# A change to a kernel

A Trainium2 kernel in raw Bass. Each change is traced through the code before it is run; then its result is given, and at the end why.

## The inputs

From the reference program:

~~~python
kernel_name = 'mk_vit_tower_d4_tok_img1024_r4_225faa'
~~~

The reference program's inputs, by name, type and shape:

~~~text
x: float32 [32, 3, 96, 96]
L0_tok_weight: float32 [256, 768]
L0_tok_class_token: float32 [1, 1, 256]
L0_tok_pos_embedding: float32 [1, 1, 256]
L0_attn_Wq: float32 [256, 256]
L0_attn_Wk: float32 [256, 256]
L0_attn_Wv: float32 [256, 256]
L0_attn_u: float32 [16, 16]
L0_attn_v: float32 [16, 16]
L0_attn_Wo: float32 [256, 256]
L0_attn_bo: float32 [256]
L0_ffn_w1: float32 [1024, 256]
L0_ffn_conv_w: float32 [1024, 1, 3]
L0_ffn_conv_b: float32 [1024]
L0_ffn_w2: float32 [256, 1024]
L1_attn_W1: float32 [256, 256]
L1_attn_b1: float32 [256]
L1_attn_W2: float32 [16, 256]
L1_attn_b2: float32 [16]
L1_attn_W3: float32 [16, 256]
L1_attn_b3: float32 [16]
L1_attn_A: float32 [256, 16]
L1_ffn_W1: float32 [4, 256, 1024]
L1_ffn_b1: float32 [4, 1024]
L1_ffn_W2: float32 [4, 1024, 256]
L1_ffn_b2: float32 [4, 256]
L1_ffn_Wu: float32 [256, 1]
L1_ffn_bu: float32 [1]
L2_attn_W_in: float32 [256, 1024]
L2_attn_conv_w: float32 [4, 1, 512]
L2_attn_conv_b: float32 [512]
L2_attn_W_x: float32 [512, 96]
L2_attn_W_dt: float32 [64, 512]
L2_attn_b_dt: float32 [512]
L2_attn_A_log: float32 [512, 16]
L2_attn_D: float32 [512]
L2_attn_W_out: float32 [512, 256]
L2_ffn_router_w: float32 [256, 16]
L2_ffn_gate_w: float32 [16, 256, 256]
L2_ffn_up_w: float32 [16, 256, 256]
L2_ffn_down_w: float32 [16, 256, 256]
L3_attn_w_ln1: float32 [256]
L3_attn_w_ln2: float32 [256]
L3_attn_W_qkvz: float32 [256, 3072]
L3_attn_W_ba: float32 [256, 16]
L3_attn_conv_w: float32 [2048, 4]
L3_attn_dt_bias: float32 [8]
L3_attn_A_log: float32 [8]
L3_attn_gate_norm_w: float32 [128]
L3_attn_W_out: float32 [1024, 256]
L3_attn_W_router: float32 [256, 8]
L3_attn_W_gate_e: float32 [8, 256, 128]
L3_attn_W_up_e: float32 [8, 256, 128]
L3_attn_W_down_e: float32 [8, 128, 256]
L3_ffn_w_ln1: float32 [256]
L3_ffn_Wq: float32 [256, 1024]
L3_ffn_Wkva: float32 [256, 64]
L3_ffn_Wkvb: float32 [32, 512]
L3_ffn_Wo: float32 [1024, 256]
L3_ffn_w_ln2: float32 [256]
L3_ffn_Wgate: float32 [256, 8]
L3_ffn_expert_bias: float32 [8]
L3_ffn_Wg: float32 [8, 256, 128]
L3_ffn_Wu: float32 [8, 256, 128]
L3_ffn_Wd: float32 [8, 128, 256]
L3_ffn_sWg: float32 [1, 256, 128]
L3_ffn_sWu: float32 [1, 256, 128]
L3_ffn_sWd: float32 [1, 128, 256]
~~~

## The kernel

This version passes the check below. Parts that the changes do not touch are left out, as marked.

~~~python
import math
from contextlib import ExitStack
import concourse.bass as bass
import numpy as np
from concourse import mybir
ALU = mybir.AluOpType
ACT = mybir.ActivationFunctionType
F32 = mybir.dt.float32
F32R = mybir.dt.float32r
BF16 = mybir.dt.bfloat16
U32 = mybir.dt.uint32
X = mybir.AxisListType.X
P = 128
B, S, D = 32, 37, 256
G = 3
TT = G * S
NT = 11
T = NT * TT
KC = D // P
NCH = 3
CH = T // NCH
BANK = 512
ROUND = 12582912.0
def sems(nc, stack, names):
    made = {n: nc.alloc_semaphore(n) for n in names.split()}
    for sem in made.values():
        nc.gpsimd.nop().then_inc(sem, 1)
    nc.all_engine_barrier()
    stack.callback(lambda: nc.clear_and_free_semaphores(list(made.values())))
    return made
def bufs(nc, stack):
    def sb(name, shape, dt=F32):
        return stack.enter_context(nc.sbuf_tensor(name, shape, dt))
# ... lines 34 to 36 left out
def chain(eng, sem, at=0):
# ... lines 38 to 44 left out
def flat2(ap):
    return ap.rearrange("p a d -> p (a d)")
def span(i, n):
    return slice(i * n, (i + 1) * n) if isinstance(i, int) else bass.ds(i * n if n > 1 else i, n)
def norm_transpose(nc, name, h, xT, ident, eps, center, w_dram=None, w_plus=0.0, x_tok=None, turn=True,
                   loads=()):
    with ExitStack() as stack:
        sb, ps = bufs(nc, stack)
# ... lines 53 to 138 left out
        def _(act):
# ... lines 140 to 152 left out
            for g, (a, b) in enumerate(groups):
                act.wait_ge(s["turned"], KC * g + 3)
                nc.scalar.activation(xT[:, 1, a * TT:b * TT], pt[:, NCH + g, 0:(b - a) * TT], ACT.Copy,
                                     scale=w[:, 1:2] if w_dram is not None else 1.0).then_inc(s["done"], 1)
def stage_tok(nc, d, h, ident):
    DIN = 768
    NK = DIN // P
    with ExitStack() as stack:
        sb, ps = bufs(nc, stack)
# ... lines 162 to 173 left out
        add = sb("tok_addend", [TT, NT, D])
# ... lines 175 to 200 left out
        def _(act):
# ... lines 202 to 211 left out
            def scaled(i):
                nc.scalar.activation(flat2(x[:, span(i, 1), :]), flat2(x[:, span(i, 1), :]), ACT.Copy,
                                     scale=r[:, span(i, 1)]).then_inc(s["tok_xr"], 1)
# ... lines 215 to 239 left out
        def _(pe):
# ... lines 241 to 244 left out
            def turn(i):
                pe.wait_ge(s["tok_q_ready"], i + 2)
                pe.wait_ge(s["tok_qT"], i + 1)
                one = flat2(qb[:, span(i, 1), :])
# ... lines 249 to 252 left out
            def product(i):
                pe.wait_ge(s["tok_qT"], i + 2)
                pe.wait_ge(s["tok_hdone"], i + 1)
                one = flat2(qT[:, span(i, 1), :])
# ... lines 257 to 266 left out
        def _(dve):
# ... lines 268 to 291 left out
            def rounded(i):
                dve.wait_ge(s["tok_xr"], i + 2)
                one = flat2(x[:, span(i, 1), :])
# ... lines 295 to 297 left out
            def add(i):
                dve.wait_ge(s["tok_mm"], i + 2)
                ht = flat2(h[:, span(i, 1), :])
                nc.vector.scalar_tensor_tensor(ht, po[0:TT, 0:D], inv[:, span(i, 1)], ht, ALU.mult, ALU.add
                                               ).then_inc(s["tok_hdone"], 1)
# ... lines 303 to 310 left out
def stage_attn0(nc, d, h, xT, ident):
    H, HG = 16, 8
    QG = 4
    NB = H // QG
    W = QG * S
    PG = (H + G - 1) // G
    with ExitStack() as stack:
        sb, ps = bufs(nc, stack)
# ... lines 319 to 357 left out
        def _(pe):
# ... lines 359 to 420 left out
            def project(i):
                pe.wait_ge(s["a_oT"], i + 2)
                for g in range(PG):
                    m = min(G, H - G * g) * 16
                    last = nc.tensor.matmul(psT[0:TT, 1, 0:D], oT[0:m, g, :], wo[0:m, g, :],
                                            start=(g == 0), stop=(g == PG - 1))
                last.then_inc(s["a_out_mm"], 1)
# ... lines 428 to 439 left out
        def _(act):
# ... lines 441 to 446 left out
            with act.Fori(0, NT) as i:
                act.wait_ge(s["a_max"], i + 2)
                act.wait_ge(s["a_turned"], i + 1)
                nc.scalar.activation(e[:, :, :], m1[:, :, :, :].rearrange("p b h j -> p (b h) j"), ACT.Exp,
                                     scale=0.25).then_inc(s["a_exp"], 1)
# ... lines 452 to 454 left out
                nc.scalar.activation(pT[:, 4, :], psT[0:TT, 1, 0:TT], ACT.Copy).then_inc(s["a_v2"], 1)
                nc.scalar.activation(pT[0:S, 5, :], psT[0:S, 1, TT:2 * TT], ACT.Copy).then_inc(s["a_v2"], 1)
# ... lines 457 to 461 left out
                nc.scalar.activation(oT[0:16, 5, :], psT[0:16, 1, TT:2 * TT], ACT.Copy).then_inc(s["a_oT"], 1)
# ... lines 463 to 486 left out
        def _(dve):
            dve.wait_ge(s["a_zero"], 2)
            n = 0
            for w in range(2):
                for c in range(KC):
                    for t in range(NCH):
                        dve.wait_ge(s["a_qk_mm"], n + 2)
                        src = psS[:, n % 4, 0:CH]
                        at = slice(t * CH, (t + 1) * CH)
# ... lines 496 to 504 left out
            def rotate(i):
# ... lines 506 to 511 left out
                for m in range(2):
                    at = bass.ds(i * TT + m, TT)
# ... lines 514 to 520 left out
            def softmax(i):
                dve.wait_ge(s["a_scores"], i + 2)
                dve.wait_ge(s["a_exp"], i + 1)
                part = [psS[0:TT, :, m * W:(m + 1) * W].rearrange("p b (h j) -> p b h j", j=S) for m in range(3)]
# ... lines 525 to 553 left out
            def add(i):
                dve.wait_ge(s["a_out_mm"], i + 2)
                link(nc.vector.tensor_tensor(tmp[:, :], psT[0:TT, 1, 0:D], bo[:, :], ALU.add))
                ht = h[:, i, :] if isinstance(i, int) else flat2(h[:, bass.ds(i, 1), :])
                nc.vector.tensor_tensor(ht, ht, tmp[:, :], ALU.add).then_inc(s["a_hdone"], 1)
# ... lines 559 to 607 left out
def stage_ffn0(nc, d, h, xT, ident):
# ... lines 609 to 611 left out
    with ExitStack() as stack:
        sb, ps = bufs(nc, stack)
# ... lines 614 to 620 left out
        s = sems(nc, stack, "f_v f_v2 f_v3 f_ones f_wsum f_wtot f_wq f_xq f_turned f_qT f_diag f_bc_mm f_bc "
# ... lines 622 to 636 left out
        bc = sb("f_bcb", [P, T])
# ... lines 638 to 651 left out
        def _(act):
# ... lines 653 to 664 left out
            def first_tap(c, u):
                act.wait_ge(s["f_hp"], 3 * c + 4)
                act.wait_ge(s["f_silu"], c)
                nc.scalar.activation(acc[u][:, :, :], hp[u][:, :, 0:S], ACT.Identity, scale=flat2(cw[:, span(c, 1), 0:1]),
                                     bias=cb[:, span(c, 1)]).then_inc(s["f_conv1"], 1)
# ... lines 670 to 741 left out
        def _(dve):
# ... lines 743 to 789 left out
            def largest(c):
                dve.wait_ge(s["f_silu"], c + 2)
                dve.wait_ge(s["f_amax"], c + 1)
                one = flat2(act1[:, span(c, 1), :])
                link2(nc.vector.scalar_tensor_tensor(amax[:, :], one, -1.0, amax[:, :], ALU.mult, ALU.max))
                nc.vector.tensor_tensor(amax[:, :], one, amax[:, :], ALU.max).then_inc(s["f_amax"], 1)
# ... lines 796 to 822 left out
            for g, (a, b) in enumerate(groups):
                nc.vector.tensor_copy(bc[:, a * TT:b * TT], pm[:, g, 0:(b - a) * TT]).then_inc(s["f_bc2"], 1)
            def add(g):
                for n in range(*groups[g]):
                    dve.wait_ge(s["f_out_mm"], n + 2)
                    nc.vector.scalar_tensor_tensor(h[:, n, :], pm[0:TT, n % NCH, 0:D], inv[:, n:n + 1], h[:, n, :],
                                                   ALU.mult, ALU.add).then_inc(s["f_hdone"], 1)
            for g, (a, b) in enumerate(groups):
                part = act1[:, :, a * TT:b * TT]
# ... lines 832 to 852 left out
def projected(nc, name, xT, layer, dst):
    w, bias, n = layer
    with ExitStack() as stack:
        _, ps = bufs(nc, stack)
        s = sems(nc, stack, f"{name}_mm {name}_done")
# ... lines 858 to 882 left out
def stage_gate1(nc, d, h, xT, ident):
    N = 16
    W = D + 2 * N
    with ExitStack() as stack:
        sb, ps = bufs(nc, stack)
# ... lines 888 to 892 left out
        s = sems(nc, stack, "g_v g_abs g_exp g_ln")
# ... lines 894 to 896 left out
        bc = sb("g_bc", [TT, NT, N])
# ... lines 898 to 900 left out
        def _(act):
            nc.scalar.activation(e[:, :, :], pre[:, :, 0:D], ACT.Abs).then_inc(s["g_abs"], 1)
            act.wait_ge(s["g_abs"], 2)
            nc.scalar.activation(e[:, :, :], e[:, :, :], ACT.Exp, scale=-1.0).then_inc(s["g_exp"], 1)
# ... lines 905 to 921 left out
def split_x(nc, name, xT, xh, xl):
    with ExitStack() as stack:
        s = sems(nc, stack, f"{name}_high {name}_low")
        block = stack.enter_context(nc.Block())
        @block.scalar
        def _(act):
            for k in range(KC):
                nc.scalar.activation(xh[:, k, :], xT[:, k, :], ACT.Copy).then_inc(s[f"{name}_high"], 1)
# ... lines 930 to 938 left out
def experts(nc, name, w_dram, w0, gates, xh, xl, h, E, U, FC, gated, up_bias=None):
    I = FC * P
    NU = 2 if gated else 1
    UPW = NU * KC * I
# ... lines 943 to 947 left out
    LAG = 1 if FC > 2 else 2
    RB = min(2, (U + 1) // 2)
    with ExitStack() as stack:
        sb, ps = bufs(nc, stack)
# ... lines 952 to 954 left out
        made = sems(nc, stack, " ".join(f"{name}_{k}" for k in names))
# ... lines 956 to 959 left out
        HW = (LAG + 1) * 4 * TT if LAG == 1 else T
# ... lines 961 to 971 left out
        units = [(u, g) for u in range(U) for g in range(3)]
# ... lines 973 to 982 left out
        def slot(t, u, g):
            bank, half = divmod(t - GROUPS[g][0], 2)
            return po[0:TT, (u * 3 + g) % 2 * 2 + bank, half * D:(half + 1) * D]
# ... lines 986 to 1009 left out
        def _(pe):
            def up(i, u, g):
                lo, hi = GROUPS[g]
                N = (hi - lo) * TT
# ... lines 1014 to 1018 left out
                for f in range(FC):
                    n = g * FC + f
                    pe.wait_ge(s["prod"], e * UP + n + 1)
                    for m in range(NU):
                        dst = pu[:, (n + u * UP) % 2, m, 0:N]
                        for k in range(KC):
                            at = (m * KC + k) * I + f * P
# ... lines 1026 to 1031 left out
            def down(i, u, g):
# ... lines 1033 to 1035 left out
                for t in range(lo, hi):
# ... lines 1037 to 1043 left out
                    for f in range(FC):
                        at = UPW + f * D
# ... lines 1046 to 1071 left out
        def _(act):
            def weights(i, u):
# ... lines 1074 to 1076 left out
                nc.scalar.activation(wh[u][:, :], w[r][:, :], ACT.Copy).then_inc(s[f"wh{r}"], 1)
            def main(i, u, n):
                g, f = divmod(n, FC)
                lo, hi = GROUPS[g]
                N = (hi - lo) * TT
# ... lines 1082 to 1085 left out
                if gated:
                    nc.scalar.activation(sg[:, n % NS, 0:N], src, ACT.Silu).then_inc(s["act"], 1)
# ... lines 1088 to 1090 left out
            def high(i, u, n):
# ... lines 1092 to 1095 left out
                at = hid_at(u, g)
# ... lines 1097 to 1117 left out
        def _(dve):
# ... lines 1119 to 1125 left out
            def add(i, u, g):
                lo, hi = GROUPS[g]
                e = i * U + u
                dve.wait_ge(s["acc"], e * NT + hi)
                for t in range(lo, hi):
                    if (t - lo) % 2 == 0:
                        dve.wait_ge(s["down_mm"], e * NT + min(t + 2, hi) + 1)
                    nc.vector.scalar_tensor_tensor(h[:, t, :], slot(t, u, g), flat2(gates[:, t:t + 1, span(e, 1)]),
                                                   h[:, t, :], ALU.mult, ALU.add).then_inc(s["acc"], 1)
                if g == 2:
                    nc.vector.nop().then_inc(s[f"used{u}"], 1)
            def unit(i, u, g, before):
                lo, hi = GROUPS[g]
                N = (hi - lo) * TT
                for f in range(FC):
                    n = g * FC + f
                    m = (i * U + u) * UP + n
                    if gated:
                        dve.wait_ge(s["act"], m + 2)
                        nc.vector.tensor_tensor(sg[:, n % NS, 0:N], sg[:, n % NS, 0:N],
                                                pu[:, (n + u * UP) % 2, 1, 0:N], ALU.mult).then_inc(s["prod"], 1)
# ... lines 1147 to 1149 left out
                    at = slice(hid_at(u, g), hid_at(u, g) + N)
# ... lines 1151 to 1154 left out
            def turn(i):
                for j, (u, g) in enumerate(units):
                    nxt = ahead(units, i, j, LAG)
# ... lines 1158 to 1164 left out
            if L:
                with dve.Fori(0, L) as i:
                    turn(i)
            turn(L)
def stage_ffn1(nc, d, h, xT, ident):
    E = 4
    with ExitStack() as stack:
        sb, ps = bufs(nc, stack)
# ... lines 1173 to 1180 left out
        with ExitStack() as inner:
            sb2, _ = bufs(nc, inner)
            s = sems(nc, inner, "e_u e_v")
# ... lines 1184 to 1217 left out
    b2 = np.zeros((4, P, D), np.float32)
    b2[:, 0] = i["L1_ffn_b2"]
    o["e_w"] = np.concatenate([up_cols(i["L1_ffn_W1"]), up_cols(i["L1_ffn_W2"]), b2], 2)
    o["e_b1"] = i["L1_ffn_b1"].reshape(4 * 8, P).T
def up_cols(w):
    e, k, n = w.shape
    return w.reshape(e, k // P, P, n).transpose(0, 2, 1, 3).reshape(e, P, -1)
def stage_scan(nc, d, h, xT, ident):
    DI, R, N, K = 512, 64, 16, 4
    C = DI // P
    SP = S + K - 1
    NB = (B + 1) // NCH
    W = C * CH
    with ExitStack() as stack:
        sb, ps = bufs(nc, stack)
        xc = sb("s_xc", [P, NCH, C, CH])
        res = sb("s_res", [P, NCH, C, CH])
# ... lines 1235 to 1247 stand in the diff
            norm_transpose(nc, "sn", h, xT, ident, 1e-5, True, loads=[
                (w_in[:, :, :], d["s_w_in"]), (w_x[:, :, :], d["s_w_x"]), (w_dt[:, :], d["s_w_dt"]),
                (cw[:, :, :], d["s_cw"]), (cb[:, :], d["s_cb"]), (b_dt[:, :], d["s_b_dt"]),
                (a[:, :, :], d["s_a"]), (dd[:, :], d["s_d"])])
            s = sems(nc, inner, "s_edge s_u s_log s_px_mm s_x s_tap0 s_taps s_xc_done s_res_done s_dbl_mm s_dbl s_dt_mm "
                                "s_dt s_e s_ln s_v s_a_exp s_bc_out s_dve")
            xp = [sb2(f"s_xp{n}", [P, B + 1, SP]) for n in range(2)]
            acc = [sb2(f"s_acc{n}", [P, B + 1, S]) for n in range(2)]
            e = sb2("s_eb", [P, NCH, C, CH])
            ln = sb2("s_lnb", [P, NCH, C, CH])
            pp = ps2("s_pp", [P, 6, BANK])
            block = inner.enter_context(nc.Block())
            @block.sync
            def _(sp):
                sp.wait_ge(s["s_dbl"], NCH + 1)
                for t in range(NCH):
                    for m in range(2):
                        sp.dma_start(bc_dram[t, :, m, :], xdbl[R + m * N:R + (m + 1) * N, t * CH:(t + 1) * CH]
# ... lines 1266 to 1268 left out
            def _(pe):
# ... lines 1270 to 1280 left out
                for t in range(NCH):
                    for c in range(C):
                        last = nc.tensor.matmul(pp[0:R + 2 * N, t, 0:CH], w_x[:, c, :], xc[:, t, c, :],
                                                start=(c == 0), stop=(c == C - 1))
                    last.then_inc(s["s_dbl_mm"], 1)
                for n in range(C * NCH):
# ... lines 1287 to 1290 left out
                    nc.tensor.matmul(pp[:, 3 + n % 3, 0:CH], w_dt[:, c * P:(c + 1) * P], xdbl[0:R, t * CH:(t + 1) * CH],
                                     start=True, stop=True).then_inc(s["s_dt_mm"], 1)
            @block.scalar
            def _(act):
                nc.scalar.activation(a[:, :, :], a[:, :, :], ACT.Exp).then_inc(s["s_a_exp"], 1)
                def first_tap(c):
# ... lines 1297 to 1299 left out
                    nc.scalar.activation(acc[c % 2][:, :, :], xp[c % 2][:, :, 0:S], ACT.Identity, scale=cw[:, c, 0:1],
                                         bias=cb[:, c:c + 1]).then_inc(s["s_tap0"], 1)
                first_tap(0)
                for c in range(C):
# ... lines 1304 to 1306 left out
                    nc.scalar.activation(xc[:, :, c, :], acc[c % 2][:, :, :].rearrange("p (t b) j -> p t (b j)", t=NCH),
                                         ACT.Silu).then_inc(s["s_xc_done"], 1)
                for n in range(C * NCH):
                    c, t = divmod(n, NCH)
                    act.wait_ge(s["s_px_mm"], C * NCH + n + 2)
                    nc.scalar.activation(res[:, t, c, :], pp[:, (C * NCH + n) % 6, 0:CH], ACT.Silu
                                         ).then_inc(s["s_res_done"], 1)
                for t in range(NCH):
                    act.wait_ge(s["s_dbl_mm"], t + 2)
                    nc.scalar.activation(xdbl[:, t * CH:(t + 1) * CH], pp[0:R + 2 * N, t, 0:CH], ACT.Copy
                                         ).then_inc(s["s_dbl"], 1)
                for t in range(NCH):
                    act.wait_ge(s["s_dt"], C * (t + 1) + 1)
                    nc.scalar.activation(e[:, t, :, :], delta[:, t, :, :], ACT.Abs).then_inc(s["s_e"], 1)
                for t in range(NCH):
                    act.wait_ge(s["s_e"], NCH + t + 1)
                    nc.scalar.activation(e[:, t, :, :], e[:, t, :, :], ACT.Exp, scale=-1.0).then_inc(s["s_e"], 1)
# ... lines 1324 to 1326 left out
            def _(pool):
                for n in range(2):
                    nc.gpsimd.memset(xp[n][:, :, :], 0.0).then_inc(s["s_edge"], 1)
                for t in range(NCH):
                    pool.wait_ge(s["s_u"], t + 2)
                    lf, ef = (flat2(x[:, t, :, :]) for x in (ln, e))
                    nc.gpsimd.tensor_tensor(lf, lf, ef, ALU.subtract).then_inc(s["s_log"], 1)
            @block.vector
            def _(dve):
# ... lines 1336 to 1363 left out
                for n in range(C * NCH):
                    t, c = divmod(n, C)
                    dve.wait_ge(s["s_dt_mm"], n + 2)
                    nc.vector.tensor_scalar(delta[:, t, c, :], pp[:, 3 + n % 3, 0:CH], b_dt[:, c:c + 1], None, ALU.add
                                            ).then_inc(s["s_dt"], 1)
                tmp = flat2(acc[0][:, :, :])
                def corrected(t):
                    dve.wait_ge(s["s_ln"], t + 2)
                    for c in range(C):
                        one, ef = tmp[:, c % 3 * CH:(c % 3 + 1) * CH], e[:, t, c, :]
                        link(nc.vector.tensor_scalar(one, ef, 1.0, None, ALU.add))
                        last = nc.vector.scalar_tensor_tensor(ef, one, -1.0, ef, ALU.add, ALU.subtract)
                    last.then_inc(s["s_u"], 1)
                    dve.wait_ge(s["s_u"], t + 2)
                def softplus(t):
                    dve.wait_ge(s["s_log"], t + 2)
                    df, lf = flat2(delta[:, t, :, :]), flat2(ln[:, t, :, :])
                    link(nc.vector.scalar_tensor_tensor(df, df, 0.0, lf, ALU.max, ALU.add))
                for t in range(NCH):
                    corrected(t)
                    if t:
                        softplus(t - 1)
# ... lines 1386 to 1524 stand in the diff
    o["s_w_dt"] = i["L2_attn_W_dt"]
    o["s_cw"] = i["L2_attn_conv_w"].reshape(4, 4, P).transpose(2, 1, 0)
    o["s_cb"] = i["L2_attn_conv_b"].reshape(4, P).T
    o["s_b_dt"] = i["L2_attn_b_dt"].reshape(4, P).T
    o["s_a"] = i["L2_attn_A_log"].reshape(4, P, 16).transpose(1, 2, 0)
    o["s_d"] = i["L2_attn_D"].reshape(4, P).T
    o["s_w_out"] = cols(i["L2_attn_W_out"], 4)
def router(sb, name, w_dram, bias_dram, iota_dram, E):
    layer, loads = linear(sb, name, w_dram, E, bias_dram)
    iota = sb(f"{name}_iota", [TT, E])
    return layer, iota, loads + [(iota[:, :], iota_dram)]
def top2_gates(nc, name, logits, gates, iota, ident, E, capacity=None):
    with ExitStack() as stack:
        sb, ps = bufs(nc, stack)
        made = sems(nc, stack, " ".join(f"{name}_{k}" for k in "v max exp hot turned cum back m8 idx".split()))
        s = {k[len(name) + 1:]: x for k, x in made.items()}
# ... lines 1541 to 1548 left out
        one = sb(f"{name}_one", [2 * E, T])
        pt = ps(f"{name}_pt", [P, NCH, BANK])
        pb = ps(f"{name}_pb", [P, BANK])
        block = stack.enter_context(nc.Block())
        @block.scalar
        def _(act):
            act.wait_ge(s["max"], 2)
            nc.scalar.activation(p[:, :, :], p[:, :, :], ACT.Exp).then_inc(s["exp"], 1)
        @block.tensor
        def _(pe):
            if capacity is not None:
                pe.wait_ge(s["hot"], 2)
                for g, (a, b) in enumerate(GROUPS):
# ... lines 1562 to 1571 left out
        def _(dve):
            link = chain(dve, s["v"])
            wide = [TT, NT, E]
            link(nc.vector.tensor_reduce(mx[:, :], logits[:, :, :], X, ALU.max))
            nc.vector.tensor_tensor(p[:, :, :], logits[:, :, :], mx[:, :].unsqueeze(2).broadcast_to(wide),
# ... lines 1577 to 1580 left out
            link(nc.vector.tensor_tensor(p[:, :, :], p[:, :, :], mx[:, :].unsqueeze(2).broadcast_to(wide), ALU.mult))
# ... lines 1582 to 1590 left out
            for k in range(2):
                last = nc.vector.tensor_tensor(hot[:, :, k, :], pick[:, :, k:k + 1].broadcast_to(wide),
                                               iota[:, :].unsqueeze(1).broadcast_to(wide), ALU.is_equal)
            if capacity is None:
                link(last)
                link(nc.vector.tensor_tensor(mx[:, :].unsqueeze(2), m8[:, :, 0:1], m8[:, :, 1:2], ALU.add))
                link(nc.vector.reciprocal(mx[:, :], mx[:, :]))
                link(nc.vector.tensor_tensor(pick[:, :, :], m8[:, :, 0:2],
                                             mx[:, :].unsqueeze(2).broadcast_to([TT, NT, 2]), ALU.mult))
                w = pick
            else:
                last.then_inc(s["hot"], 1)
                link(nc.vector.memset(one[:, :], 1.0))
# ... lines 1604 to 1620 left out
def stage_moe2(nc, d, h, xT, ident):
    E = 16
    capacity = max(1, math.ceil(B * S * 2 / E * 1.25))
    with ExitStack() as stack:
        sb, _ = bufs(nc, stack)
# ... lines 1626 to 1640 left out
def stage_delta(nc, d, h, xT, ident):
    HK, HV, DK, K = 4, 8, 128, 4
# ... lines 1643 to 1646 left out
    with ExitStack() as stack:
        sb, ps = bufs(nc, stack)
# ... lines 1649 to 1658 left out
        with ExitStack() as inner:
            sb2, ps2 = bufs(nc, inner)
            s = sems(nc, inner, "dc_in dc_edge dc_v dc_v2 dc_beta dc_e dc_ln dc_al "
# ... lines 1662 to 1695 left out
            def _(act):
                act.wait_ge(s["dc_in"], 33)
                nc.scalar.activation(al[:, :], al[:, :], ACT.Exp).then_inc(s["dc_al"], 1)
                nc.scalar.activation(e[:, :, :], ba[:, :, HV:], ACT.Abs).then_inc(s["dc_e"], 1)
                act.wait_ge(s["dc_e"], 2)
                nc.scalar.activation(e[:, :, :], e[:, :, :], ACT.Exp, scale=-1.0).then_inc(s["dc_e"], 1)
# ... lines 1702 to 1705 left out
                def first_tap(i, u):
# ... lines 1707 to 1713 left out
                    nc.scalar.activation(acc[u][:, :, :], xp[u][:, :, 0:S], ACT.Copy,
                                         scale=flat2(cw[:, span(2 * i + u, 1), 0:1])).then_inc(v[f"dc_tap{u}"], 1)
# ... lines 1716 to 1753 left out
        with ExitStack() as inner:
            sb2, ps2 = bufs(nc, inner)
            s = sems(nc, inner, "dl_in dl_sq dl_sum dl_ss dl_root dl_r dl_bc_mm dl_bc dl_v")
# ... lines 1757 to 1770 left out
            def _(act):
                for c in range(8):
                    nc.scalar.activation(sq[:, c, :], mix[:, c, :], ACT.Square).then_inc(s["dl_sq"], 1)
                for t in range(NCH):
                    at = slice(t * CH, (t + 1) * CH)
                    act.wait_ge(s["dl_ss"], t + 2)
                    nc.scalar.activation(root[:, at], ss[:, at], ACT.Sqrt).then_inc(s["dl_root"], 1)
# ... lines 1778 to 1795 left out
            def _(dve):
# ... lines 1797 to 1801 left out
                def inverse_root(t):
                    at = slice(t * CH, (t + 1) * CH)
# ... lines 1804 to 1808 left out
                    nc.vector.tensor_tensor(r[:, at], r[:, at], root[:, at], ALU.mult).then_inc(s["dl_r"], 1)
                def scale(t):
                    for c in range(8):
                        n = 8 * t + c
                        dve.wait_ge(s["dl_bc_mm"], n + 2)
                        at = mix[:, c, t * CH:(t + 1) * CH]
                        nc.vector.tensor_tensor(at, at, pb[:, n % 4, 0:CH], ALU.mult).then_inc(s["dl_bc"], 1)
# ... lines 1816 to 1820 left out
        with ExitStack() as inner:
            sb2, ps2 = bufs(nc, inner)
            s = sems(nc, inner, "da_in da_gm da_ks da_dec_mm da_kk_mm da_exp da_kept da_v da_out da_p")
# ... lines 1824 to 1831 left out
            wide = [TT, HV, TT]
            @block.sync
            def _(sp):
                sp.dma_start(m[:, :, :], d["d_masks"]).then_inc(s["da_in"], 16)
                with sp.Fori(0, NT) as i:
                    sp.wait_ge(s["da_kept"], i + 2)
                    for q in range(G):
                        at = slice(q * S, (q + 1) * S)
# ... lines 1840 to 1875 left out
            def _(act):
                with act.Fori(0, NT) as i:
# ... lines 1878 to 1881 left out
                    for n in (1, 0):
                        act.wait_ge(s["da_p" if n == 0 else "da_kept"], i + 1)
                        nc.scalar.activation(ex[:, n, :, :].rearrange("p (o h) x -> p o (h x)", o=2),
                                             pd[0:TT, 2 * n:2 * n + 2, 0:W2], ACT.Exp).then_inc(s["da_exp"], 1)
            @block.vector
            def _(dve):
                dve.wait_ge(s["da_in"], 17)
                V = 4
                with dve.Fori(0, NT) as i:
# ... lines 1891 to 1898 left out
                    one = ex[:, 1, :, :].rearrange("p (c r) x -> p c r x", r=2)
# ... lines 1900 to 1912 left out
        with ExitStack() as inner:
            sb2, ps2 = bufs(nc, inner)
            s = sems(nc, inner, "di_in di_zero di_v di_out")
            NG = B * HV // P
# ... lines 1917 to 1934 left out
            def _(dve):
# ... lines 1936 to 1939 left out
                for i in range(1, S):
                    half = i // 2 if i >= 16 else 0
                    blocks = [(0, half or i, 0), (half, i, half)][:2 if half else 1]
                    at, ones = 0, []
                    for lo, hi, j in blocks:
                        n = NG * (hi - lo) * (i - j)
                        one = pr[:, at:at + n].rearrange("p (g c j) -> p g c j", g=NG, c=hi - lo)
# ... lines 1947 to 1956 left out
        with ExitStack() as inner:
            sb2, ps2 = bufs(nc, inner)
            s = sems(nc, inner, "do_in do_zero do_t do_vs do_ps do_xs do_v_mm do_vb do_u_mm do_u do_o_mm do_z_mm "
# ... lines 1960 to 1977 left out
            wide = [TT, HV, DK]
# ... lines 1979 to 1981 left out
            def _(sp):
# ... lines 1983 to 1986 left out
                with sp.Fori(0, NT) as i:
                    sp.wait_ge(s["do_u_mm"], i + 1)
                    for q in range(G):
                        at = slice(q * S, (q + 1) * S)
# ... lines 1991 to 1993 left out
            def _(pool):
                nc.gpsimd.memset(tm[:, :, :], 0.0).then_inc(s["do_zero"], 1)
                pool.wait_ge(s["do_half"], 2)
                def stage_v(i):
                    pool.wait_ge(s["do_v_mm"], i + 1)
                    nc.gpsimd.tensor_copy(vs[:, :, :], mix[:, 2 * HK:CV, span(i, TT)]).then_inc(s["do_vs"], 1)
                def stage_x(i):
                    pool.wait_ge(s["do_z_mm"], i + 1)
                    nc.gpsimd.tensor_copy(xs[:, :, :], xT[:, :, span(i, TT)]).then_inc(s["do_xs"], 1)
# ... lines 2003 to 2019 left out
            def _(pe):
# ... lines 2021 to 2044 left out
                def outputs(i):
                    pe.wait_ge(s["do_u"], i + 2)
                    pe.wait_ge(s["do_ps"], i + 2)
                    pe.wait_ge(s["do_core"], i + 1)
                    for c in range(HV):
                        last = nc.tensor.matmul(po[0:TT, c // 4, (c % 4) * DK:(c % 4 + 1) * DK], pm[:, c, :],
                                                ub[:, c, :], start=True, stop=True)
                    last.then_inc(s["do_o_mm"], 1)
# ... lines 2053 to 2059 left out
                def project(i, ahead):
                    pe.wait_ge(s["do_c"], i + 2)
                    pe.wait_ge(s["do_z"], i + ahead + 2)
                    for c in range(HV):
                        last = nc.tensor.matmul(pz[0:TT, 0, 0:D], cT[:, c, :], wo[:, c, :], start=(c == 0),
                                                stop=(c == HV - 1))
                    last.then_inc(s["do_out_mm"], 1)
# ... lines 2067 to 2080 left out
            def _(act):
# ... lines 2082 to 2085 left out
                def copy_u(i):
                    act.wait_ge(s["do_u_mm"], i + 2)
                    act.wait_ge(s["do_o_mm"], i + 1)
                    nc.scalar.activation(ub[:, :, :], heads(pu), ACT.Copy).then_inc(s["do_u"], 1)
# ... lines 2090 to 2133 left out
                def add(i):
                    dve.wait_ge(s["do_out_mm"], i + 2)
                    ht = flat2(h[:, span(i, 1), :])
                    nc.vector.tensor_tensor(ht, ht, pz[0:TT, 0, 0:D], ALU.add).then_inc(s["do_h"], 1)
# ... lines 2138 to 2150 left out
def stage_moe3(nc, d, h, xT, ident):
    with ExitStack() as stack:
        sb, ps = bufs(nc, stack)
        E = 8
# ... lines 2155 to 2164 left out
def layout_delta(i, o):
# ... lines 2166 to 2177 left out
    scale = np.where(np.arange(8) < 4, P ** -0.5, 1.0)
# ... lines 2179 to 2187 left out
def stage_mla(nc, d, h, xT, ident):
    H, HD, NOPE = 16, 64, 32
    C = H * HD // P
    with ExitStack() as stack:
        sb, ps = bufs(nc, stack)
# ... lines 2193 to 2196 left out
        with ExitStack() as inner:
            sb2, ps2 = bufs(nc, inner)
# ... lines 2199 to 2206 left out
            s = sems(nc, inner, "lp_mm lp_raw lp_sw_mm lp_rot lp_v lp_k_mm lp_k lp_done")
# ... lines 2208 to 2244 left out
            def _(act):
                for n, (_, m, _, _) in enumerate(jobs):
# ... lines 2247 to 2249 left out
                    nc.scalar.activation(raw[n % 2][0:m, :].rearrange("p (t n) -> p t n", t=NCH), pp[0:m, :, 0:CH],
                                         ACT.Copy).then_inc(s["lp_raw"], 1)
                for c in range(C):
                    act.wait_ge(s["lp_k_mm"], c + 2)
                    nc.scalar.activation(kT[:, c, :].rearrange("p (t n) -> p t n", t=NCH),
                                         (pp, pw)[c % 2][:, :, 0:CH], ACT.Copy).then_inc(s["lp_k"], 1)
            @block.vector
            def _(dve):
                link = chain(dve, s["lp_v"])
                for n, (_, m, _, dst) in enumerate(jobs):
                    one = dst if n else dst[:, :]
# ... lines 2261 to 2271 left out
                    nc.vector.tensor_tensor(one, one, sw[0:m, :], ALU.add).then_inc(s["lp_rot"], 1)
                    dve.wait_ge(s["lp_rot"], n + 2)
        with ExitStack() as inner:
            sb2, ps2 = bufs(nc, inner)
            s = sems(nc, inner, "la_in la_zero la_qs la_kx la_lat la_s_mm la_sc la_max la_exp la_sum la_turned la_pT "
# ... lines 2277 to 2304 left out
            def _(pool):
                nc.gpsimd.memset(kx[:, :, :, :], 0.0).then_inc(s["la_zero"], 1)
                with pool.Fori(0, NT) as i:
                    pool.wait_ge(s["la_s_mm"], i + 1)
                    nc.gpsimd.tensor_copy(qs[:, :, :], q[:, :, bass.ds(i * TT, TT)]).then_inc(s["la_qs"], 1)
# ... lines 2310 to 2312 left out
            def _(act):
                act.wait_ge(s["la_zero"], 2)
                def keys(i):
                    act.wait_ge(s["la_s_mm"], i + 1)
                    for n in range(2):
                        at = slice(n * HD, (n + 1) * HD)
# ... lines 2319 to 2361 left out
            def _(pe):
# ... lines 2363 to 2413 left out
                def project(i):
                    pe.wait_ge(s["la_oT"], i + 2)
                    for n in range(NQ):
                        last = nc.tensor.matmul(psT[0:TT, 1, 0:D], oT[:, n, :], wo[:, n, :], start=(n == 0),
                                                stop=(n == NQ - 1))
                    last.then_inc(s["la_out_mm"], 1)
# ... lines 2420 to 2439 left out
            def _(dve):
# ... lines 2441 to 2452 left out
                def add(i):
                    dve.wait_ge(s["la_out_mm"], i + 2)
                    ht = flat2(h[:, span(i, 1), :])
                    nc.vector.tensor_tensor(ht, ht, psT[0:TT, 1, 0:D], ALU.add).then_inc(s["la_h"], 1)
                def scale(i):
# ... lines 2458 to 2485 left out
def stage_moe4(nc, d, h, xT, ident):
    with ExitStack() as stack:
        sb, ps = bufs(nc, stack)
        E = 8
# ... lines 2490 to 2495 left out
        one = sb("l_one", [TT, NT, 1])
# ... lines 2497 to 2565 left out
    add = np.zeros((B + 1, S, D), f)
# ... lines 2567 to 2575 left out
        sb, _ = bufs(nc, stack)
        h = sb("h", [TT, NT, D])
        xT = sb("xT", [P, KC, T + 1])
        ident = sb("ident", [P, P])
# ... lines 2580 to 2622 left out
~~~

## The check

Each version is built for the chip and then run in the instruction-level simulator with its race detector on. The run must end, and the outputs must be finite and agree with the reference within bounds. A version can fail by a data race, a semaphore race, a deadlock, NaN or inf, wrong values, a read of memory that it has not written, or a refusal by the build. The simulator fills memory that was never written with NaN and refuses most reads of bytes that still belong to an earlier tile. The race detector takes semaphore waits and drains, with what follows from them, as order. Queue order serves between TensorE's matmuls and transposes, except in the row-tile case below; on another engine it does not order a compute instruction's write after an earlier compute instruction's read, whatever the distance. It also counts as data races, when nothing orders them, two engines on one PSUM bank and 32-partition quadrant, reads included; two matmuls from different row tiles of one tiling mode into one bank and quadrant; and two Pool instructions in which different Q7 cores both read or both write the same 16 partitions, the cores being counted from each operand's start partition. A wait on an engine's compute instruction covers its earlier compute instructions. Most reads of SBUF or PSUM bytes last written under another tensor's name are refused, padding included.

## Change 1, to the kernel above

~~~diff
--- before.py
+++ after.py
@@ -1235,13 +1235,13 @@
         delta = sb("s_delta", [P, NCH, C, CH])
         a = sb("s_a", [P, N, C])
         dd = sb("s_d", [P, C])
-        xdbl = sb("s_xdbl", [R + 2 * N, T])
         bc_dram = nc.dram_tensor("s_bc", (NCH, N, 2, CH), F32, kind="Internal").ap()
         with ExitStack() as inner:
             sb2, ps2 = bufs(nc, inner)
             w_in = sb2("s_w_in", [P, KC, 2 * DI])
             w_x = sb2("s_w_x", [P, C, R + 2 * N])
             w_dt = sb2("s_w_dt", [R, DI])
+            xdbl = sb2("s_xdbl", [R + 2 * N, T])
             cw = sb2("s_cw", [P, C, K])
             cb = sb2("s_cb", [P, C])
             b_dt = sb2("s_b_dt", [P, C])
@@ -1386,139 +1386,171 @@
                 softplus(NCH - 1)
         with ExitStack() as inner:
             sb2, ps2 = bufs(nc, inner)
-            NBC = 4
-            s = sems(nc, inner, "c_du c_exp c_start c_zero c_y_mm c_y c_ym c_w c_out_mm c_out " +
-                     " ".join(f"c_da{u} c_dbu{u} c_scan{u} c_yt{u} c_sum{u}" for u in range(2)) +
-                     "".join(f" c_bc{b}" for b in range(NBC)))
-            v = s
+            HC, YB, DB = 2, 6, 4
+            HW = HC * CH
+            units = [(t, c) for t in range(NCH) for c in range(0, C, HC)]
+            K2 = len(units) * N
+            on_pool = [n % 8 in (2, 5, 7) for n in range(N)]
+            at = [(u, n) for u in range(len(units)) for n in range(N)]
+            pooled = [0]
+            for _, n in at:
+                pooled.append(pooled[-1] + on_pool[n])
+            s = sems(nc, inner, "c_du c_dg c_w c_zero c_exp c_da c_dbu c_scan c_vec c_pool c_sum c_ym c_out_mm c_out "
+                     + " ".join(f"c_bc{n}" for n in range(N)))
             du = sb2("c_dub", [P, NCH, C, CH])
-            bc = [sb2(f"c_bcb{b}", [P, 2, CH]) for b in range(NBC)]
-            da = [sb2(f"c_dab{u}", [P, W]) for u in range(2)]
-            dbu = [sb2(f"c_dbub{b}", [P, W]) for b in range(NBC)]
-            st = [sb2(f"c_st{u}", [P, W]) for u in range(2)]
-            zero = sb2("c_zerob", [P, CH], BF16)
+            bc = [sb2(f"c_bcb{n}", [P, 2, CH]) for n in range(N)]
+            dbu = [sb2(f"c_dbub{b}", [P, HW]) for b in range(DB)]
+            st = [sb2(f"c_st{b}", [P, HW]) for b in range(YB)]
+            dg = sb2("c_dgb", [P, C, P])
+            zero = sb2("c_zerob", [P, HW // S])
             w_out = sb2("c_w_out", [P, C, D])
             ycol = sb2("c_ycol", [P, C, T])
-            pc = ps2("c_pc", [P, C, BANK])
+            da = [ps2(f"c_da{u}", [P, 2 * BANK]) for u in range(2)]
+            pc = ps2("c_pc", [P, HC, BANK])
             po = ps2("c_po", [P, 2, BANK])
             block = inner.enter_context(nc.Block())
             done = [(t * CH) // TT for t in range(NCH + 1)]
             def slot(t, n):
                 bank, half = divmod(n - done[t], 2)
                 return po[0:TT, bank, half * D:(half + 1) * D]
+            def wide(ap):
+                return ap.rearrange("p (c n) -> p c n", c=HC)
             @block.sync
             def _(sp):
+                def load(t, n):
+                    sp.dma_start(bc[n][:, :, :].rearrange("p m n -> p (m n)"),
+                                 bc_dram[t, n:n + 1].rearrange("a m n -> a (m n)").broadcast_to([P, 2 * CH])
+                                 ).then_inc(s[f"c_bc{n}"], 16)
+                for n in range(4):
+                    load(0, n)
                 sp.dma_start(w_out[:, :, :], d["s_w_out"]).then_inc(s["c_w"], 16)
-                def load(t, i, b):
-                    sp.dma_start(bc[b][:, :, :].rearrange("p m n -> p (m n)"),
-                                 bc_dram[t, span(NBC * i + b, 1)].rearrange("a m n -> a (m n)")
-                                 .broadcast_to([P, 2 * CH])).then_inc(s[f"c_bc{b}"], 16)
-                for b in range(NBC):
-                    load(0, 0, b)
-                for t in range(NCH):
-                    with sp.Fori(0 if t else 1, N // NBC) as i:
-                        for b in range(NBC):
-                            m = t * 8 + 2 * i + b // 2
-                            sp.wait_ge(s[f"c_dbu{b % 2}"], m)
-                            sp.wait_ge(s[f"c_yt{b % 2}"], m)
-                            load(t, i, b)
+                for n in range(4, N):
+                    load(0, n)
+                for t in range(1, NCH):
+                    for n in range(N):
+                        k = (2 * t - 1) * N + n
+                        sp.wait_ge(s["c_dbu"], k + 2)
+                        if on_pool[n]:
+                            sp.wait_ge(s["c_pool"], pooled[k + 1] + 1)
+                        else:
+                            sp.wait_ge(s["c_vec"], k + 2)
+                        load(t, n)
             @block.scalar
             def _(act):
                 act.wait_ge(s["c_zero"], 2)
-                for t in range(NCH):
-                    with act.Fori(0, N // 2) as i:
-                        for u in range(2):
-                            act.wait_ge(v[f"c_scan{u}"], t * 8 + i + 1)
-                            for c in range(C):
-                                last = nc.scalar.activation(da[u][:, c * CH:(c + 1) * CH], delta[:, t, c, :], ACT.Exp,
-                                                            scale=flat2(a[:, bass.ds(2 * i + u, 1), c:c + 1]))
-                            last.then_inc(s["c_exp"], 1)
-                            act.wait_ge(s["c_exp"], t * 16 + 2 * i + u + 2)
-                            nc.scalar.activation(da[u][:, :].rearrange("p (b j) -> p b j", j=S)[:, :, 0:1],
-                                                 zero[:, 0:W // S].unsqueeze(2), ACT.Copy).then_inc(v[f"c_da{u}"], 1)
+                for k, (u, n) in enumerate(at):
+                    t, c0 = units[u]
+                    if k >= 2:
+                        act.wait_ge(s["c_vec"], k)
+                    for c in range(HC):
+                        last = nc.scalar.activation(da[k % 2][:, c * CH:(c + 1) * CH], delta[:, t, c0 + c, :], ACT.Exp,
+                                                    scale=a[:, n, c0 + c:c0 + c + 1])
+                    last.then_inc(s["c_exp"], 1)
+                    act.wait_ge(s["c_exp"], k + 2)
+                    nc.scalar.activation(da[k % 2][:, 0:HW].rearrange("p (b j) -> p b j", j=S)[:, :, 0:1],
+                                         zero[:, :].unsqueeze(2), ACT.Copy).then_inc(s["c_da"], 1)
             @block.gpsimd
             def _(pool):
-                pool.wait_ge(s["c_du"], 2)
-                def inputs(t, i, b):
-                    pool.wait_ge(s[f"c_bc{b}"], (t * (N // NBC) + i) * 16 + 17)
-                    nc.gpsimd.tensor_tensor(dbu[b][:, :].rearrange("p (c n) -> p c n", c=C), du[:, t, :, :],
-                                            bc[b][:, 0:1, :].broadcast_to([P, C, CH]), ALU.mult
-                                            ).then_inc(s[f"c_dbu{b % 2}"], 1)
-                for b in range(NBC):
-                    inputs(0, 0, b)
-                for t in range(NCH):
+                def inputs(k):
+                    u, n = at[k]
+                    t, c0 = units[u]
                     pool.wait_ge(s["c_du"], t + 2)
-                    with pool.Fori(0 if t else 1, N // NBC) as i:
-                        for b in range(NBC):
-                            pool.wait_ge(s[f"c_scan{b % 2}"], t * 8 + 2 * i + b // 2)
-                            inputs(t, i, b)
+                    pool.wait_ge(s[f"c_bc{n}"], t * 16 + 17)
+                    if k >= DB:
+                        pool.wait_ge(s["c_vec"], k - DB + 2)
+                    nc.gpsimd.tensor_tensor(wide(dbu[k % DB][:, :]), du[:, t, c0:c0 + HC, :],
+                                            bc[n][:, 0:1, :].broadcast_to([P, HC, CH]), ALU.mult
+                                            ).then_inc(s["c_dbu"], 1)
+                def outputs(k):
+                    n = at[k][1]
+                    pool.wait_ge(s["c_vec"], k + 2)
+                    one = wide(st[k % YB][:, :])
+                    nc.gpsimd.tensor_tensor(one, one, bc[n][:, 1:2, :].broadcast_to([P, HC, CH]), ALU.mult
+                                            ).then_inc(s["c_pool"], 1)
+                for k in range(DB - 1):
+                    inputs(k)
+                for k, (u, n) in enumerate(at):
+                    if k + DB - 1 < K2:
+                        inputs(k + DB - 1)
+                    if on_pool[n]:
+                        outputs(k)
             @block.tensor
             def _(pe):
-                def project(t):
-                    pe.wait_ge(s["c_ym"], t + 2)
-                    pe.wait_ge(s["c_out"], done[t] + 1)
-                    for n in range(done[t], done[t + 1]):
-                        for c in range(C):
-                            last = nc.tensor.matmul(slot(t, n), ycol[:, c, n * TT:(n + 1) * TT], w_out[:, c, :],
-                                                    start=(c == 0), stop=(c == C - 1))
+                def project(t, n):
+                    pe.wait_ge(s["c_ym"], 2 * t + 3)
+                    if t:
+                        pe.wait_ge(s["c_out"], done[t] + 1)
+                    for c in range(C):
+                        last = nc.tensor.matmul(slot(t, n), ycol[:, c, n * TT:(n + 1) * TT], w_out[:, c, :],
+                                                start=(c == 0), stop=(c == C - 1))
                     last.then_inc(s["c_out_mm"], 1)
-                pe.wait_ge(s["c_zero"], 2)
-                pe.wait_ge(s["c_w"], 17)
-                for t in range(NCH):
-                    if t:
-                        project(t - 1)
-                    for c in range(C):
-                        nc.tensor.matmul(pc[:, c, 0:CH], zero[:, 0:P], zero[:, :], start=True, stop=False,
+                pe.wait_ge(s["c_dg"], C + 1)
+                for u, (t, c0) in enumerate(units):
+                    pe.wait_ge(s["c_ym"], u + 1)
+                    for c in range(HC):
+                        nc.tensor.matmul(pc[:, c, 0:CH], dg[:, c0 + c, :], xc[:, t, c0 + c, :], start=True, stop=False,
                                          skip_group_check=True)
-                    with pe.Fori(0, N // 2) as i:
-                        for u in range(2):
-                            pe.wait_ge(v[f"c_yt{u}"], t * 8 + i + 2)
-                            for c in range(C):
-                                last = nc.tensor.matmul(pc[:, c, 0:CH], ident[:, :], st[u][:, c * CH:(c + 1) * CH],
-                                                        start=False, stop=False, skip_group_check=True)
-                            last.then_inc(v[f"c_sum{u}"], 1)
-                    for c in range(C):
-                        last = nc.tensor.matmul(pc[:, c, 0:CH], zero[:, 0:P], zero[:, :], start=False, stop=True,
-                                                skip_group_check=True)
-                    last.then_inc(s["c_y_mm"], 1)
-                project(NCH - 1)
+                    for n in range(N):
+                        k = u * N + n
+                        if on_pool[n]:
+                            pe.wait_ge(s["c_pool"], pooled[k + 1] + 1)
+                        else:
+                            pe.wait_ge(s["c_vec"], k + 2)
+                        for c in range(HC):
+                            last = nc.tensor.matmul(pc[:, c, 0:CH], ident[:, :], st[k % YB][:, c * CH:(c + 1) * CH],
+                                                    start=False, stop=(n == N - 1), skip_group_check=True)
+                        last.then_inc(s["c_sum"], 1)
+                        if t and c0 == 0 and 4 <= n < 4 + done[t] - done[t - 1]:
+                            if n == 4 and t == 1:
+                                pe.wait_ge(s["c_w"], 17)
+                            project(t - 1, done[t - 1] + n - 4)
+                for n in range(done[NCH - 1], NT):
+                    project(NCH - 1, n)
             @block.vector
             def _(dve):
-                def add(t):
-                    dve.wait_ge(s["c_out_mm"], t + 2)
-                    for n in range(done[t], done[t + 1]):
-                        nc.vector.tensor_tensor(h[:, n, :], h[:, n, :], slot(t, n), ALU.add).then_inc(s["c_out"], 1)
+                def add(n):
+                    t = max(x for x in range(NCH) if done[x] <= n)
+                    dve.wait_ge(s["c_out_mm"], n + 2)
+                    nc.vector.tensor_tensor(h[:, n, :], h[:, n, :], slot(t, n), ALU.add).then_inc(s["c_out"], 1)
+                def evict(u):
+                    t, c0 = units[u]
+                    dve.wait_ge(s["c_sum"], (u + 1) * N + 1)
+                    nc.vector.tensor_tensor(ycol[:, c0:c0 + HC, t * CH:(t + 1) * CH], pc[:, :, 0:CH],
+                                            res[:, t, c0:c0 + HC, :], ALU.mult).then_inc(s["c_ym"], 1)
                 nc.vector.memset(zero[:, :], 0.0).then_inc(s["c_zero"], 1)
-                for t in range(NCH):
+                nc.vector.tensor_tensor(du[:, 0, :, :], delta[:, 0, :, :], xc[:, 0, :, :], ALU.mult
+                                        ).then_inc(s["c_du"], 1)
+                for c in range(C):
+                    nc.vector.tensor_scalar(dg[:, c, :], ident[:, :], dd[:, c:c + 1], None, ALU.mult
+                                            ).then_inc(s["c_dg"], 1)
+                for t in range(1, NCH):
                     nc.vector.tensor_tensor(du[:, t, :, :], delta[:, t, :, :], xc[:, t, :, :], ALU.mult
                                             ).then_inc(s["c_du"], 1)
-                for t in range(NCH):
-                    with dve.Fori(0, N // NBC) as i:
-                        for b in range(NBC):
-                            u = b % 2
-                            m = t * 8 + 2 * i + b // 2
-                            dve.wait_ge(v[f"c_da{u}"], m + 2)
-                            dve.wait_ge(v[f"c_dbu{u}"], m + 2)
-                            dve.wait_ge(v[f"c_sum{u}"], m + 1)
-                            nc.vector.tensor_tensor_scan(st[u][:, :], da[u][:, :], dbu[b][:, :], 0.0, ALU.mult, ALU.add
-                                                         ).then_inc(v[f"c_scan{u}"], 1)
-                            dve.wait_ge(v[f"c_scan{u}"], m + 2)
-                            dve.wait_ge(v[f"c_bc{b}"], (t * (N // NBC) + i) * 16 + 17)
-                            nc.vector.tensor_tensor(st[u][:, :].rearrange("p (c n) -> p c n", c=C),
-                                                    st[u][:, :].rearrange("p (c n) -> p c n", c=C),
-                                                    bc[b][:, 1:2, :].broadcast_to([P, C, CH]), ALU.mult
-                                                    ).then_inc(v[f"c_yt{u}"], 1)
-                    if t:
-                        add(t - 1)
-                    dve.wait_ge(s["c_y_mm"], t + 2)
-                    for c in range(C):
-                        last = nc.vector.scalar_tensor_tensor(ycol[:, c, t * CH:(t + 1) * CH], xc[:, t, c, :],
-                                                              dd[:, c:c + 1], pc[:, c, 0:CH], ALU.mult, ALU.add)
-                    last.then_inc(s["c_y"], 1)
-                    dve.wait_ge(s["c_y"], t + 2)
-                    part = ycol[:, :, t * CH:(t + 1) * CH]
-                    nc.vector.tensor_tensor(part, part, res[:, t, :, :], ALU.mult).then_inc(s["c_ym"], 1)
-                add(NCH - 1)
+                for k, (u, n) in enumerate(at):
+                    t, c0 = units[u]
+                    dve.wait_ge(s["c_da"], k + 2)
+                    dve.wait_ge(s["c_dbu"], k + 2)
+                    if k >= YB:
+                        dve.wait_ge(s["c_sum"], k - YB + 2)
+                    da_k = da[k % 2][:, 0:HW]
+                    if on_pool[n]:
+                        nc.vector.tensor_tensor_scan(st[k % YB][:, :], da_k, dbu[k % DB][:, :], 0.0, ALU.mult, ALU.add
+                                                     ).then_inc(s["c_vec"], 1)
+                    else:
+                        nc.vector.tensor_tensor_scan(da_k, da_k, dbu[k % DB][:, :], 0.0, ALU.mult, ALU.add
+                                                     ).then_inc(s["c_scan"], 1)
+                        dve.wait_ge(s["c_scan"], k - pooled[k] + 2)
+                        dve.wait_ge(s[f"c_bc{n}"], t * 16 + 17)
+                        nc.vector.tensor_tensor(wide(st[k % YB][:, :]), wide(da_k),
+                                                bc[n][:, 1:2, :].broadcast_to([P, HC, CH]), ALU.mult
+                                                ).then_inc(s["c_vec"], 1)
+                    if u and n == 2:
+                        evict(u - 1)
+                    if t and c0 == 0 and 8 <= n < 8 + done[t] - done[t - 1]:
+                        add(done[t - 1] + n - 8)
+                evict(len(units) - 1)
+                for n in range(done[NCH - 1], NT):
+                    add(n)
 def layout_scan(i, o):
     o["s_w_in"] = cols(i["L2_attn_W_in"], KC)
     o["s_w_x"] = cols(i["L2_attn_W_x"], 4)
~~~

### Trace

1. Hunks in order.
- `xdbl` moves from `sb` to `sb2`, so its 1221 fp32 columns end with the first inner stack.
- The second inner stack is rewritten: `units` (6 pairs of t and c0), `K2 = 96`, `on_pool` for n = 2, 5, 7, 10, 13, 15, and the prefix count `pooled`.
- There are 14 named semaphores plus 16 `c_bc{n}`.
- `da` becomes two PSUM tensors of two banks each, `pc` takes 2 banks, `po` 2.
- `bc` has 16 buffers, `dbu` 4, `st` 6; `dg` is new; `zero` is fp32 [P, 22].
- sync: loads per n, reloads for t = 1, 2.
- scalar: two Exps and a zeroing copy into `da[k % 2]`.
- gpsimd: `inputs` and, for some n, an in-place `outputs`.
- tensor: a diagonal product starts each `pc` bank, then 16 identity sums; `project(t, n)` now runs per token.
- vector: `du`, `dg`, scan, multiply, `evict`, and `add(n)` per token.

2. Space. PSUM: 2 x 2 + 2 + 2 = 8 banks, exactly all. SBUF in bytes per partition, inner: `du` 19536, `bc` 16 x 3256 = 52096, `dbu` 13024, `st` 19536, `dg` 2048, `zero` 88, `w_out` 4096, `ycol` 19536, sum 129960. Outer: `xc`, `res`, `delta` 58608, `a` 256, `dd` 16, `h` 11264, `xT` 9776, `ident` 512, sum 80432. The total is 210392 against about 208 KiB. About 2.6 KB remains; the 4884 bytes of `xdbl` would not have fitted. Allocations in left-out lines of the main function, if any, are not visible, so no refusal can be shown.

3. Does the earlier end of `xdbl` expose the DMA into `bc_dram`? Its readers sit in the first inner block. The lines after the `sp.dma_start(bc_dram[...])` call are left out, so the final wait is not visible. Nothing printed shows a fault.

4. Operands. The scan takes `da_k` (PSUM) and `dbu` (SBUF); the multiply takes `wide(da_k)` and `bc`; `evict` takes `pc` and `res`. Each has one PSUM tensor input, which VectorE allows. GpSimd touches only SBUF. `da`, `pc` and `po` are fp32. The copy shape is [P, 22, 1] on both sides, since 814 / 37 = 22. `dg[:, c, :]` is the identity with rows scaled by `dd`, so the product is dd times `xc`, replacing the removed `scalar_tensor_tensor`. Values agree.

5. `da` reuse. Semaphores start at 1. ACT at k waits `c_vec >= k`, meaning k-1 finished steps, 0 to k-2. At k = 2 that is step 0, the last user of `da[0]`. At k = 95 it is step 93. Zeroing waits `c_exp >= k + 2`, after both Exps. DVE waits `c_da >= k + 2`. Different k parity means different banks, so ACT and DVE do not share one.

6. `dbu` and `st`. `inputs(4)` waits `c_vec >= 2`, step 0 done. DVE at k = 6 waits `c_sum >= 2`, sum 0 done, and that sum followed `c_pool` or `c_vec`. For n = 2: `outputs(2)` waits `c_vec >= 4`, and PE waits `c_pool >= pooled[3] + 1 = 2`. For k = 3, `c_scan >= 3 - 1 + 2 = 4`: scans 0, 1, 3. The counts match.

7. `bc` reload. load(1, 2) has k = 18 and waits `c_dbu >= 20` and `c_pool >= pooled[19] + 1 = 8`: pool steps 2, 5, 7, 10, 13, 15, 18. Both halves of the old buffer have been read. The waits `t * 16 + 17` equal 17, 33, 49, the full counts, and each reload follows the previous one's consumers.

8. Could the loop lock? `evict(u - 1)` comes after DVE step 16u + 2 and needs sums up to 16u - 1. The last of those needs `outputs(16u - 1)`, which follows `inputs(16u + 2)` on Pool, needing `c_vec >= 16u`, step 16u - 2. DVE at 16u + 2 needs only sum 16u - 4. PE's unit u waits `c_ym >= u + 1`, which `evict(u - 1)` supplies. DVE first needs a sum of unit u at step 16u + 6. No cycle appears.

9. `pc` accumulation. Each c has its own bank; the diagonal product has `start=True`, and the sums follow without it. Products into `po` between them lie in other banks. `evict` reads after all 16 sums, and the next start waits for it.

10. `po`, now per token. `done` = [0, 3, 7, 11]. `slot` puts two tokens into one bank: tokens 0 and 1 in bank 0, 2 in bank 1; then 3, 4 / 5, 6; then 7, 8 / 9, 10. The old code waited for the whole group before any `add`. The new one has `dve.wait_ge(s["c_out_mm"], n + 2)` in `add(n)` and one increment per `project`. The question is whether project(n + 1) can run beside `add(n)` in the same bank.

11. First trip, t = 1, u = 2. PE issues project(0, 0) after sum 36, project(0, 1) after sum 37, project(0, 2) after sum 38. DVE issues add(0) after step 40, with `c_out_mm >= 2`, which covers token 0 only. Could `c_sum` cover token 1? DVE's latest such wait, at k = 40, is `c_sum >= 36`, sum 34, before project(0, 1). In the other direction, before project(0, 1) PE waited `c_pool` for step 37, which reaches DVE step 37, not add(0) after step 40. The `c_out` wait in `project` is skipped for t = 0. Neither side orders the other.

12. The footprints are `po[0:TT, 0, 0:D]` read by VectorE and `po[0:TT, 0, D:2 * D]` written by TensorE. With D = 256 these are the two halves of one 2 KiB bank, on quadrants 0 to 3. The Trainium skill's PSUM page says disjoint columns of one bank and quadrant still collide, and asks for guarding by bank. The check counts that as a data race.

13. Tail: PE runs project(2, 7), (2, 8), (2, 9), (2, 10) back to back after `c_ym >= 7` and `c_out >= 8`. DVE runs add(7) once `c_out_mm >= 9`, while project(2, 8) is issued into the same bank 0. The unordered pair meets here with no pacing between it. Tokens 3 and 4, at u = 4, have the same missing order.

14. Weighing. The recurrence, buffer counts, reloads and accumulation hold, and space fits on the printed sums. The per-token `add` reads a bank whose other half PE may be writing, with no semaphore covering it, first at tokens 0 and 1 and most plainly at 7 and 8. The forecast is a PSUM bank data race between `add(n)` and the next `project`.

Verdict before the run: it fails with a data race (chance of passing: 6 in 100).

### Result

The version failed with a data race.

~~~text
PsumBankConflict: PSUM bank conflict (core 0): DVE READ(c_po) and the earlier PE WRITE(c_po) both use PSUM bank 6, partitions 0-31, and nothing orders them: the earlier instruction is PE instruction #2969 and engine DVE is only synchronized with PE instructions through #2963.
Prior Instruction I-7092 :  PE Matmult out=[dt.float32@c_po_set+256:[[1024, 111], [1, 256]]] in=[dt.float32@c_w_out_set+768:[[1024, 128], [1, 256]], dt.float32@c_ycol_set+3774:[[4884, 128], [1, 111]]] start_tensor_calc=False stop_tensor_calc=True tile_size=(128, 128) tile_position=(0, 0)  update:S[c_out_mm]++1
Current Instruction I-7580 : DVE TensorTensor wait:S[c_out_mm]>=2 out=[dt.float32@h_set:[[2816, 111], [1, 256]]] in=[dt.float32@h_set:[[2816, 111], [1, 256]], dt.float32@c_po_set:[[1024, 111], [1, 256]]] op=AluOpType.add  update:S[c_out]++1
~~~

## Trying a fix

Steps 11 and 12 found this. PE #2969, `c_po+256` with `c_ycol+3774`, is token 1's last product; `c_out_mm>=2` reaches only #2963, token 0's. Both use bank 6. `add(n)` must wait for its whole group, which cures step 13's tail too.

~~~diff
--- before.py
+++ after.py
@@ -1511,5 +1511,5 @@
                 def add(n):
                     t = max(x for x in range(NCH) if done[x] <= n)
-                    dve.wait_ge(s["c_out_mm"], n + 2)
+                    dve.wait_ge(s["c_out_mm"], done[t + 1] + 1)
                     nc.vector.tensor_tensor(h[:, n, :], h[:, n, :], slot(t, n), ALU.add).then_inc(s["c_out"], 1)
                 def evict(u):
~~~

The waits become 4, 8 and 12, so no product of a group is open while `add` reads. The next group already waits for `c_out` at `done[t] + 1`. The new risk is deadlock: the first `add` follows step 8 of its unit, while the last product follows sum 7 at most, which needs step 7 only. No space changes. A fault hidden behind this one remains possible, but the traced counts hold. Chance of passing: 90 in 100.

The patched version passed the check.

The run confirms that the group-wide wait removes the race without a deadlock; the version was not run on a chip. That `add(n)` "must wait for its whole group" says too much: it needs order only against the products into its own bank. The patch adds more order than that: `add(0)` also waits for token 2 in the other bank, and in the tail `add(7)` and `add(8)` lose their possible overlap with the products of tokens 9 and 10. "needs step 7 only" omits `c_pool`: sum 7 also waits for `outputs` of that step.

## Why change 1 failed

The deciding rule stands on the Trainium skill's PSUM page: disjoint columns of one bank and quadrant still collide. In the kernel before the change, one increment followed the whole group and `add(t)` waited for it, so no read began with a product of its bank outstanding. By that page a chip raises `PSUM_COLLISION` and may return wrong data whenever the accesses overlap in time. That the back-to-back tail is the likeliest place is inferred from the code.

The trace in hindsight. The forecast was right. Steps 10 to 12 decided it. Step 13's pair, tokens 7 and 8, has the same gap and is closed by the same repaired wait; the message does not name it.

Recounting gives 210392 bytes, `c_sum >= 36` at step 40, `pooled[19]` = 7 and `done` = [0, 3, 7, 11].

Steps 2 and 3 rested partly on left-out lines. The patched version keeps the same buffers and the same `bc_dram` traffic, and it passed, which settles both doubts for this check.

To carry over. When a group's single completion count is split into one count per tile, check whether two tiles share a PSUM bank and quadrant: another engine's read of one tile and the write of the other must then be ordered, whichever of the two comes first.
